# A change to a kernel

A Trainium2 kernel in raw Bass. Each change is traced through the code before it is run; then its result is given, and at the end why.

## The inputs

From the reference program:

~~~python
kernel_name = 'mk_seq_postln_d2_jaxref_r8_3eb1c5'
~~~

The reference program's inputs, by name, type and shape:

~~~text
L0_attn_x: float32 [16, 256, 128]
L0_attn_norm_scale: float32 [128]
L0_attn_wq: float32 [128, 16, 64]
L0_attn_wk: float32 [128, 16, 64]
L0_attn_wv: float32 [128, 16, 64]
L0_attn_w_out: float32 [16, 64, 128]
L0_attn_b_out: float32 [128]
L0_ffn_router_w: float32 [128, 8]
L0_ffn_router_b: float32 [8]
L0_ffn_sw1: float32 [128, 256]
L0_ffn_sb1: float32 [256]
L0_ffn_sw2: float32 [256, 128]
L0_ffn_sb2: float32 [128]
L0_ffn_rw1: float32 [8, 128, 256]
L0_ffn_rb1: float32 [8, 256]
L0_ffn_rw2: float32 [8, 256, 128]
L0_ffn_rb2: float32 [8, 128]
L1_attn_Wqkv: float32 [384, 128]
L1_attn_Wproj: float32 [128, 128]
L1_attn_bproj: float32 [128]
L1_ffn_router_w: float32 [8, 128]
L1_ffn_w1: float32 [8, 512, 128]
L1_ffn_w2: float32 [8, 128, 512]
~~~

## The kernel

This version passes the check below. Parts that the changes do not touch are left out, as marked.

~~~python
import concourse.bass as bass
from concourse import mybir
from contextlib import ExitStack
F32 = mybir.dt.float32
ALU = mybir.AluOpType
ACT = mybir.ActivationFunctionType
AX = mybir.AxisListType
P = 128
ROWS, S, D = 16, 256, 128
NT = S // P
H, DH = 16, 64
HP = H // 2
E = 8
HID0, HID1 = 256, 512
M0, M1 = HID0 // P, HID1 // P
NH1, DH1 = 16, 8
LN_EPS, RMS_EPS = 1e-5, 1e-6
FIRST, LAST = 2, ROWS - 2
FILL_B = {(0, 0): ["WT0"], (0, 1): ["D0p0", "D0p1"], (1, 0): ["D0p2"], (1, 1): ["D0p3", "D0base"],
          (2, 1): ["X2T"], (3, 0): ["LQ0", "LQ1"]}
FILL_C = {(2, 0): ["D1e0"], (2, 1): ["D1e1"], (3, 1): ["D1e2"], (4, 0): ["D1e3"], (5, 0): ["D1e4"],
          (6, 0): ["D1e5"]}
def fill_units(it, s, place):
    b, c = 1 <= it <= ROWS, 2 <= it <= ROWS + 1
    return (FILL_B.get((s, place), []) if b else []) + (FILL_C.get((s, place), []) if c else [])
def pe_units(it):
    a, b, c, nxt = it < ROWS, 1 <= it <= ROWS, 2 <= it <= ROWS + 1, it < ROWS - 1
    order = []
    rings = {"A": ["A0", "A1"], "F": ["F0", "F1"], "G": ["F0", "F1", "T0", "T1"]}
    turn = {k: 0 for k in rings}
    def put(ring, *names, on=True):
        for name in names if on else ():
            banks = rings.get(ring, [ring])
            order.append((name, banks[turn.get(ring, 0) % len(banks)]))
            if ring in turn:
                turn[ring] += 1
    put("A", "QK0", "V0", on=a)
    put("S0", "S0", on=a)
    put("S1", "S1", on=a)
    put("A", "QK1", "V1", "V2", "V3", on=a)
    for s in range(HP):
        put("S0", f"S{2 * s + 2}", on=a and s + 1 < HP)
        put("S1", f"S{2 * s + 3}", on=a and s + 1 < HP)
        put("A", f"O{s - 1}", on=a and s >= 1)
        put("F", *fill_units(it, s, 0))
        put("T0", f"T{2 * s}", on=a)
        put("T1", f"T{2 * s + 1}", on=a)
        put("A", f"QK{s + 2}", on=a and s + 2 < HP)
        put("F", *fill_units(it, s, 1))
    put("A", f"O{HP - 1}", on=a)
    put("F", "D1e6", on=c)
    put("A", "OUT", on=a)
    put("F", "D1e7", on=c)
    put("F", "AOT", "PROJ", on=b)
    put("A", "X1T", "R0", on=a)
    put("G", *[f"U0_{u}" for u in range(E + 1)], on=a)
    put("F", "X3T", "R1", on=b)
    put("G", *[f"U1_{u}" for u in range(2 * E - 4)], on=b)
    put("A", "HT", on=nxt)
    put("G", *[f"U1_{u}" for u in range(2 * E - 4, 2 * E)], on=b)
    return order
PRE = [("HT", "A0")]
BANKS = ["S0", "S1", "T0", "T1", "A0", "A1", "F0", "F1"]
def count_units(it):
    seen = {k: 0 for k in BANKS}
    for units in [PRE] + [pe_units(i) for i in range(it)]:
        for _, bank in units:
            seen[bank] += 1
    return seen
class Iteration:
    def __init__(self, it, step, banks):
        self.it, self.step, self.banks = it, step, banks
        self.a, self.b, self.c = it < ROWS, 1 <= it <= ROWS, 2 <= it <= ROWS + 1
        self.next = it < ROWS - 1
        seen, self.nth = count_units(it), {}
        self.per = {k: 0 for k in BANKS}
        for name, bank in pe_units(it):
            seen[bank] += 1
            self.per[bank] += 1
            self.nth[name] = (bank, seen[bank])
    def at(self, lag, per, k):
        return (self.it - lag) * per + k + self.step * per
    def fill(self, name, before=0):
        bank, n = self.nth[name]
        return self.banks[bank][1], n - before + self.step * self.per[bank]
    def drain(self, name, before=0):
        bank, n = self.nth[name]
        return self.banks[bank][2], n - before + self.step * self.per[bank]
    def bank(self, name):
        return self.banks[self.nth[name][0]][0]
class Before(Iteration):
    def __init__(self, banks):
        self.it, self.step, self.banks = -1, 0, banks
        self.a = self.b = self.c = False
        self.next = True
        self.nth, self.per = {"HT": ("A0", 1)}, {k: 0 for k in BANKS}
def transformer_blocks(nc, x_in, norm_scale, wq_in, wk_in, wv_in, wo_in, b_out_in,
# ... lines 98 to 100 left out
    with ctx:
        def sb(name, *shape):
            return ctx.enter_context(nc.sbuf_tensor(name, list(shape), F32))
        def sem(name):
            return ctx.enter_context(nc.semaphore(name))
        wq, wk, wv = (sb(n, P, H * DH) for n in ("wq", "wk", "wv"))
        wo = sb("wo", P, HP, D)
        nscale = sb("nscale", P, 1)
        b_out = sb("b_out", P, 1, D)
        bproj = sb("bproj", P, 1, D)
        router0 = sb("router0", P, E)
        router0_b = sb("router0_b", P, 1, E)
        router1 = sb("router1", P, E)
        up0 = sb("up0", P, E + 1, HID0)
        up0_b = sb("up0_b", P, E + 1, M0)
        down0 = sb("down0", P, E + 1, M0, D)
        down0_b = sb("down0_b", E + 1, D)
        wqkv1 = sb("wqkv1", P, 3 * D)
        wproj = sb("wproj", P, D)
        up1 = sb("up1", P, E, HID1)
        down1 = sb("down1", P, E, M1, D)
# ... lines 122 to 139 left out
        y1 = sb("y1", P, NT, D)
        x1 = sb("x1", P, NT, D)
        x1T = sb("x1T", P, S)
# ... lines 143 to 145 left out
        x2_plus = sb("x2_plus", P, NT, D)
# ... lines 147 to 156 left out
        aoT = sb("aoT", P, S)
        y3 = sb("y3", P, NT, D)
        x3 = sb("x3", P, NT, D)
        x3T = sb("x3T", P, S)
        hid1 = sb("hid1", P, E, M1, S)
        y4 = sb("y4", P, NT, D)
# ... lines 163 to 174 left out
        var_eps = [sb(f"var_eps{i}", P, NT) for i in range(4)]
        std_inv = [sb(f"std_inv{i}", P, NT) for i in range(4)]
        banks = {}
        for n in BANKS:
            t = ctx.enter_context(nc.psum_tensor(f"bank_{n}", [P, 512], F32))
            banks[n] = (t, sem(f"filled_{n}"), sem(f"drained_{n}"))
        w_loaded = sem("w_loaded")
        consts_ready = sem("consts_ready")
        wq_scaled = sem("wq_scaled")
        x_loaded = sem("x_loaded")
        sq_ready = sem("sq_ready")
        rms_ready = sem("rms_ready")
        h_ready = sem("h_ready")
        xplus_ready = sem("xplus_ready")
        probs_ready = sem("probs_ready")
        max_ready = sem("max_ready")
        stats_ready = [sem(f"stats_ready{i}") for i in range(4)]
        std_ready = [sem(f"std_ready{i}") for i in range(4)]
        ln_ready = [sem(f"ln_ready{i}") for i in range(4)]
        shifted_ready = [sem(f"shifted_ready{i}") for i in range(2)]
        rexp_ready = [sem(f"rexp_ready{i}") for i in range(2)]
        gates_ready = sem("gates_ready")
        x2plus_ready = sem("x2plus_ready")
        score_ready = sem("score_ready")
        exp1_ready = sem("exp1_ready")
        prod_ready = sem("prod_ready")
        pv1_ready = sem("pv1_ready")
        ao_ready = sem("ao_ready")
        stored = sem("stored")
        def run(eng, body, before=None):
            if before:
                before(Before(banks))
            for it in range(FIRST):
                body(Iteration(it, 0, banks))
            with eng.Fori(0, LAST - FIRST + 1) as step:
                body(Iteration(FIRST, step, banks))
            for it in range(LAST + 1, ROWS + 2):
                body(Iteration(it, 0, banks))
        def settled(eng, step):
            eng.drain()
        def head_pairs(t, hs):
            full = [P, hs.stop - hs.start, NH1, DH1]
            return (qkv1[:, t, hs, 0, :].rearrange("p h (a d) -> p h a d", a=1).broadcast_to(full),
                    qkv1[:, t, :, 1, :].rearrange("p (a g) d -> p a g d", a=1).broadcast_to(full))
        n_loads = [0]
        block = ctx.enter_context(nc.Block())
        @block.sync
        def _(sp):
            def load(dst, src):
                sp.dma_start(dst, src).then_inc(w_loaded, 16)
                n_loads[0] += 16
            def load_x(row):
                sp.dma_start(x_row[:], x_in[row, :, :].rearrange("(t p) d -> p t d", p=P)).then_inc(x_loaded, 16)
            def replicate(src, n):
                return bass.AP(src.tensor, src.offset, [[0, P], [1, n]])
            load_x(0)
            sp.dma_start(nscale[:], norm_scale.rearrange("(p a) -> p a", a=1)).then_inc(stored, 16)
            for dst, src in ((wv, wv_in), (wq, wq_in), (wk, wk_in)):
                load(dst[:], src.rearrange("d h e -> d (h e)"))
            load(wo[:], wo_in.rearrange("h e d -> (h e) d").rearrange("(s p) d -> p s d", p=P))
            load(b_out[:, 0, :], replicate(b_out_in, D))
            load(bproj[:, 0, :], replicate(bproj_in, D))
            load(router0_b[:, 0, :], replicate(router0_b_in, E))
            load(router0[:], router0_in)
            load(router1[:], router1_in)
            load(up0[:, 0:E, :], rw1_in.rearrange("e d h -> d e h"))
            load(up0[:, E, :], sw1_in)
            load(up0_b[:, 0:E, :], rb1_in)
            load(up0_b[:, E, :], sb1_in)
            load(down0[:, 0:E, :, :].rearrange("p e k d -> p (e k) d"), rw2_in.rearrange("e h d -> (e h) d").rearrange("(k p) d -> p k d", p=P))
            load(down0[:, E, :, :], sw2_in.rearrange("(k p) d -> p k d", p=P))
            load(down0_b[0:E, :], rb2_in)
            load(down0_b[E:E + 1, :], sb2_in.rearrange("(a d) -> a d", a=1))
            load(wqkv1[:], wqkv1_in)
            load(wproj[:], wproj_in)
            load(up1[:], w1_in)
            load(down1[:], w2_in)
            def body(v):
                if v.next:
                    sp.wait_ge(h_ready, v.at(0, 1, 1))
                    sp.wait_ge(xplus_ready, v.at(0, 1, 1))
                    load_x(v.it + 1 + v.step)
                if v.c:
                    sp.wait_ge(ln_ready[3], v.at(2, 1, 1))
                    sp.dma_start(out[v.it - 2 + v.step, :, :].rearrange("(t p) d -> p t d", p=P), x4[:]).then_inc(stored, 16)
            run(sp, body)
            sp.wait_ge(stored, 16 * (ROWS + 1))
        @block.gpsimd
        def _(pool):
            g = nc.gpsimd
            g.memset(ident[:], 0.0).then_inc(consts_ready, 1)
            pool.wait_ge(consts_ready, 1)
            g.affine_select(out=ident[:], in_=ident[:], compare_op=ALU.not_equal, fill=1.0, base=0,
                            pattern=[[-1, P]], channel_multiplier=1)
            g.memset(minus_half[:], -0.5)
            for i in range(2):
                g.memset(top2[i][:], -3.0e38)
                g.memset(gates[i][:, :, E:E + 1], 1.0)
            g.memset(ln_eps[:], LN_EPS)
            g.memset(rms_eps[:], RMS_EPS)
            g.memset(one_over_d[:], 1.0 / D).then_inc(consts_ready, 1)
            pool.wait_ge(consts_ready, 2)
            pool.wait_ge(w_loaded, n_loads[0])
            def inverse_std(v, i, lag):
                pool.wait_ge(stats_ready[i], v.at(lag, 1, 1))
                settled(pool, g.tensor_tensor(var_eps[i][:], mv[i][:, :, 1], ln_eps[:], ALU.add))
                g.tensor_tensor(std_inv[i][:], var_eps[i][:], minus_half[:], ALU.pow).then_inc(std_ready[i], 1)
            def rms(v):
                pool.wait_ge(sq_ready, v.at(-1, 1, 1))
                settled(pool, g.tensor_tensor(mean_sq[:], sum_sq[:], one_over_d[:], ALU.mult))
                settled(pool, g.tensor_tensor(mean_sq[:], mean_sq[:], rms_eps[:], ALU.add))
                g.tensor_tensor(rms_inv[:], mean_sq[:], minus_half[:], ALU.pow).then_inc(rms_ready, 1)
            def plus(v):
                pool.wait_ge(x_loaded, v.at(-1, 16, 16))
                if v.a:
                    pool.wait_ge(*v.drain("OUT"))
                g.tensor_tensor(x_plus[:], x_row[:], b_out[:, 0:1, :].broadcast_to([P, NT, D]), ALU.add).then_inc(xplus_ready, 1)
            def head_product(v):
                pool.wait_ge(*v.drain("LQ1"))
                for half in range(2):
                    hs = slice(half * 8, half * 8 + 8)
                    q, k = head_pairs(1, hs)
                    ins = g.tensor_tensor(prod[:, 1, hs], q, k, ALU.mult)
                ins.then_inc(prod_ready, 1)
            def value_product(v, t):
                pool.wait_ge(exp1_ready, v.at(1, NT, t + 1))
                for half in range(2):
                    hs = slice(half * 8, half * 8 + 8)
                    ins = g.tensor_tensor(
                        pv1[:, t, hs], exp1[:, t, hs].rearrange("p h (a g) -> p h a g", a=1).broadcast_to([P, 8, DH1, NH1]),
                        qkv1[:, t, :, 2, :].rearrange("p g (a d) -> p a d g", a=1).broadcast_to([P, 8, DH1, NH1]), ALU.mult)
                ins.then_inc(pv1_ready, 1)
            def body(v):
                if v.b:
                    inverse_std(v, 1, 1)
                    pool.wait_ge(ln_ready[1], v.at(1, 1, 1))
                    g.tensor_tensor(x2_plus[:], x2[:], bproj[:, 0:1, :].broadcast_to([P, NT, D]), ALU.add).then_inc(x2plus_ready, 1)
                    head_product(v)
                    value_product(v, 0)
                    value_product(v, 1)
                if v.a:
                    inverse_std(v, 0, 0)
                if v.c:
                    inverse_std(v, 3, 2)
                if v.b:
                    inverse_std(v, 2, 1)
                if v.next:
                    rms(v)
                    plus(v)
            def before(v):
                rms(v)
                plus(v)
            run(pool, body, before)
        @block.scalar
        def _(act):
            sc = nc.scalar
            act.wait_ge(w_loaded, n_loads[0])
            act.wait_ge(consts_ready, 2)
            sc.activation(wq[:], wq[:], ACT.Copy, scale=float(DH) ** -0.5).then_inc(wq_scaled, 1)
            def squares_of(v):
                act.wait_ge(x_loaded, v.at(-1, 16, 16))
                for t in range(NT):
                    ins = sc.activation(squares[:, t, :], x_row[:, t, :], ACT.Square, accum_out=sum_sq[:, t:t + 1])
                ins.then_inc(sq_ready, 1)
            def copy_out(v, name, dst, src):
                act.wait_ge(*v.fill(name))
                sc.activation(dst, src, ACT.Copy).then_inc(v.drain(name)[0], 1)
            def v_out(v, n):
                t, half = n // 2, n % 2
                copy_out(v, f"V{n}", values[:, t, half * 512:half * 512 + 512], v.bank(f"V{n}")[:, :])
            def o_out(v, s):
                copy_out(v, f"O{s}", oT[:, s, :], v.bank(f"O{s}")[:, 0:S])
            def qk_out(v, s):
                copy_out(v, f"QK{s}", qk[:, s % 2], v.bank(f"QK{s}")[:, :].rearrange("p (a n) -> p a n", a=2))
            def softmax_exp(v, h):
                act.wait_ge(max_ready, v.at(0, H, h + 1))
                for t in range(NT):
                    ins = sc.activation(probs[:, h // 2 % 2, h % 2, t, :], v.bank(f"S{h}")[:, t * S:(t + 1) * S], ACT.Exp,
                                        bias=neg_max[:, h, t:t + 1],
                                        accum_out=row_sum[:, h // 2 % 2, h % 2 * NT + t:h % 2 * NT + t + 1])
                ins.then_inc(v.drain(f"S{h}")[0], 1)
            def probsT_out(v, h):
                copy_out(v, f"T{h}", probsT[:, h % 2], v.bank(f"T{h}")[:, :].rearrange("p (k q) -> p k q", k=NT))
            def router_exp(v, i):
                lag = i + 1
                act.wait_ge(shifted_ready[i], v.at(lag, 1, 1))
                sc.activation(rexp[i][:], shifted[i][:], ACT.Exp).then_inc(rexp_ready[i], 1)
            def head_exp(v, t):
                act.wait_ge(score_ready, v.at(1, NT, t + 1))
                sc.activation(exp1[:, t], score1[:, t], ACT.Exp, scale=1.0 / 8.0).then_inc(exp1_ready, 1)
            def gelu0(v, u):
                act.wait_ge(*v.fill(f"U0_{u}"))
                for m in range(M0):
                    ins = sc.activation(hid0[:, u, m, :], v.bank(f"U0_{u}")[:, m * S:(m + 1) * S], ACT.Gelu,
                                        bias=up0_b[:, u, m:m + 1])
                ins.then_inc(v.drain(f"U0_{u}")[0], 1)
            def gelu1(v, u):
                act.wait_ge(*v.fill(f"U1_{u}"))
                e, m = u // 2, u % 2 * 2
                sc.activation(hid1[:, e, m:m + 2, :], v.bank(f"U1_{u}")[:, :].rearrange("p (m n) -> p m n", m=2),
                              ACT.Gelu).then_inc(v.drain(f"U1_{u}")[0], 1)
            def fill_out(v, s, place):
                for name in fill_units(v.it, s, place):
                    if name == "X2T":
                        copy_out(v, name, x2T[:], v.bank(name)[:, 0:S])
                    if name in ("LQ0", "LQ1"):
                        copy_out(v, name, qkv1[:, int(name[2])].rearrange("p h c d -> p (h c d)"), v.bank(name)[:, 0:3 * D])
            def body(v):
                if v.a:
                    qk_out(v, 0)
                if v.b:
                    router_exp(v, 0)
                if v.c:
                    router_exp(v, 1)
                if v.a:
                    v_out(v, 0)
                    qk_out(v, 1)
                    softmax_exp(v, 0)
                    softmax_exp(v, 1)
                    v_out(v, 2)
                for s in range(HP):
                    if v.a and s + 1 < HP:
                        softmax_exp(v, 2 * s + 2)
                        softmax_exp(v, 2 * s + 3)
                    if v.a and s >= 1:
                        o_out(v, s - 1)
                    fill_out(v, s, 0)
                    if v.a:
                        probsT_out(v, 2 * s)
                        probsT_out(v, 2 * s + 1)
                        if s + 2 < HP:
                            qk_out(v, s + 2)
                    fill_out(v, s, 1)
                    if v.b and s in (4, 5):
                        head_exp(v, s - 4)
                if v.a:
                    o_out(v, HP - 1)
                if v.b:
                    copy_out(v, "AOT", aoT[:], v.bank("AOT")[:, 0:S])
                if v.a:
                    for u in range(E + 1):
                        gelu0(v, u)
                if v.next:
                    squares_of(v)
                if v.b:
                    for u in range(2 * E):
                        gelu1(v, u)
            run(act, body, squares_of)
        @block.vector
        def _(dve):
            ve = nc.vector
            dve.wait_ge(w_loaded, n_loads[0])
            dve.wait_ge(stored, 16)
            dve.wait_ge(consts_ready, 2)
            def head_max(v, h):
                dve.wait_ge(*v.fill(f"S{h}"))
                ve.tensor_reduce(neg_max[:, h, :], v.bank(f"S{h}")[:, :].rearrange("p (t k) -> p t k", t=NT),
                                 AX.X, ALU.max, negate=True).then_inc(max_ready, 1)
            def normalise(v, s):
                for j in range(2):
                    dve.wait_ge(*v.drain(f"S{2 * s + j}"))
                settled(dve, ve.reciprocal(row_inv[:, s % 2, :], row_sum[:, s % 2, :]))
                for j in range(2):
                    for t in range(NT):
                        n = j * NT + t
                        ins = ve.tensor_scalar(probs[:, s % 2, j, t, :], probs[:, s % 2, j, t, :], row_inv[:, s % 2, n:n + 1],
                                               None, ALU.mult)
                    ins.then_inc(probs_ready, 1)
            def v_out(v, n):
                dve.wait_ge(*v.fill(f"V{n}"))
                ve.tensor_copy(values[:, n // 2, n % 2 * 512:n % 2 * 512 + 512], v.bank(f"V{n}")[:, :]).then_inc(v.drain(f"V{n}")[0], 1)
            def ln_stats(v, i, y, lag):
                for t in range(NT):
                    settled(dve, ve.bn_stats(stats[i][:, t, :], y[:, t, :]))
                for t in range(NT):
                    ins = ve.bn_aggr(mv[i][:, t, :], stats[i][:, t, :])
                ins.then_inc(stats_ready[i], 1)
            def ln_apply(v, i, y, dst, lag):
                dve.wait_ge(std_ready[i], v.at(lag, 1, 1))
                for t in range(NT):
                    ins = ve.tensor_scalar(dst[:, t, :], y[:, t, :], mv[i][:, t, 0:1], std_inv[i][:, t:t + 1],
                                           ALU.subtract, ALU.mult)
                ins.then_inc(ln_ready[i], 1)
            def route(v, i):
                for t in range(NT):
                    settled(dve, ve.max(top8[i][:, t, :], logits[i][:, t, :]))
                settled(dve, ve.tensor_copy(top2[i][:, :, 0:2], top8[i][:, :, 0:2]))
                for t in range(NT):
                    settled(dve, ve.match_replace(marked[i][:, t, :], top2[i][:, t, :], logits[i][:, t, :], -3.0e38))
                ve.tensor_tensor(shifted[i][:], logits[i][:], top8[i][:, :, 0:1].broadcast_to([P, NT, E]),
                                 ALU.subtract).then_inc(shifted_ready[i], 1)
                settled(dve, ve.tensor_tensor(marked[i][:], marked[i][:], logits[i][:], ALU.not_equal))
            def gate(v, i, lag):
                dve.wait_ge(rexp_ready[i], v.at(lag, 1, 1))
                settled(dve, ve.reduce_sum(rsum[i][:], rexp[i][:], AX.X))
                settled(dve, ve.reciprocal(rsum[i][:], rsum[i][:]))
                settled(dve, ve.tensor_tensor(marked[i][:], marked[i][:], rexp[i][:], ALU.mult))
                ins = ve.tensor_tensor(gates[i][:, :, 0:E], marked[i][:], rsum[i][:].rearrange("p (t a) -> p t a", a=1).broadcast_to([P, NT, E]),
                                       ALU.mult)
                if i == 0:
                    ins.then_inc(gates_ready, 1)
                settled(dve, ins)
            def mix(v, name, i, experts, acc, first):
                dve.wait_ge(*v.fill(name))
                y = v.bank(name)[:, 0:len(experts) * NT * D].rearrange("p (j t d) -> p j t d", j=len(experts), t=NT)
                for j, e in enumerate(experts):
                    src = first if e == 0 else acc
                    for t in range(NT):
                        ins = ve.scalar_tensor_tensor(acc[:, t, :], y[:, j, t, :], gates[i][:, t, e:e + 1], src[:, t, :],
                                                      ALU.mult, ALU.add)
                    if e == experts[-1]:
                        ins.then_inc(v.drain(name)[0], 1)
                    settled(dve, ins)
            def head_product(v):
                dve.wait_ge(*v.drain("LQ0"))
                q, k = head_pairs(0, slice(0, NH1))
                settled(dve, ve.tensor_tensor(prod[:, 0], q, k, ALU.mult))
            def head_scores(v, t):
                if t == 1:
                    dve.wait_ge(prod_ready, v.at(1, 1, 1))
                settled(dve, ve.reduce_sum(score1[:, t], prod[:, t], AX.X))
                settled(dve, ve.reduce_max(max1[:], score1[:, t], AX.X))
                ve.tensor_tensor(score1[:, t], score1[:, t], max1[:].rearrange("p (h a) -> p h a", a=1).broadcast_to([P, NH1, NH1]),
                                 ALU.subtract).then_inc(score_ready, 1)
            def head_mix(v, t):
                dve.wait_ge(exp1_ready, v.at(1, NT, t + 1))
                settled(dve, ve.reduce_sum(sum1[:], exp1[:, t], AX.X))
                settled(dve, ve.reciprocal(inv1[:], sum1[:]))
                dve.wait_ge(pv1_ready, v.at(1, NT, t + 1))
                settled(dve, ve.reduce_sum(ao[:, t], pv1[:, t], AX.X))
                ve.tensor_tensor(ao[:, t], ao[:, t], inv1[:].rearrange("p (h a) -> p h a", a=1).broadcast_to([P, NH1, DH1]),
                                 ALU.mult).then_inc(ao_ready, 1)
            def input_norm(v):
                dve.wait_ge(rms_ready, v.at(-1, 1, 1))
                dve.wait_ge(x_loaded, v.at(-1, 16, 16))
                for t in range(NT):
                    ins = ve.tensor_scalar(h_row[:, t, :], x_row[:, t, :], rms_inv[:, t:t + 1], None, ALU.mult)
                ins.then_inc(h_ready, 1)
                dve.wait_ge(*v.fill("HT"))
                ve.tensor_scalar(hT[:], v.bank("HT")[:, 0:S], nscale[:, 0:1], None, ALU.mult).then_inc(v.drain("HT")[0], 1)
            def residual(v, name, y, x):
                dve.wait_ge(*v.fill(name))
                ve.tensor_tensor(y[:], v.bank(name)[:, 0:NT * D].rearrange("p (t d) -> p t d", t=NT),
                                 x[:], ALU.add).then_inc(v.drain(name)[0], 1)
                dve.drain()
            def transposed_out(v, name, xT):
                dve.wait_ge(*v.fill(name))
                ve.tensor_copy(xT[:], v.bank(name)[:, 0:S]).then_inc(v.drain(name)[0], 1)
            def fill_out(v, s, place):
                for name in fill_units(v.it, s, place):
                    if name == "WT0":
                        dve.wait_ge(*v.fill("WT0"))
                        ve.tensor_copy(gates0T[:], v.bank("WT0")[0:E + 1, 0:S]).then_inc(v.drain("WT0")[0], 1)
                    if name[:3] == "D0p":
                        p = int(name[3:])
                        mix(v, name, 0, (2 * p, 2 * p + 1), y2, x1)
                    if name == "D0base":
                        residual(v, name, y2, y2)
                        ln_stats(v, 1, y2, 1)
                    if name[:3] == "D1e":
                        mix(v, name, 1, (int(name[3:]),), y4, x3)
            def body(v):
# ... lines 537 to 545 left out
                if v.c:
                    gate(v, 1, 2)
                for s in range(HP):
                    if v.a and s + 1 < HP:
                        head_max(v, 2 * s + 2)
                        head_max(v, 2 * s + 3)
                    if v.b and s == 2:
                        ln_apply(v, 1, y2, x2, 1)
                    fill_out(v, s, 0)
                    if v.b and s in (4, 5):
                        head_scores(v, s - 4)
                    if v.b and s in (6, 7):
                        head_mix(v, s - 6)
                    if v.a and s + 1 < HP:
                        normalise(v, s + 1)
                    fill_out(v, s, 1)
                    if v.b and s == 3:
                        head_product(v)
                if v.c:
                    mix(v, "D1e6", 1, (6,), y4, x3)
                if v.a:
                    dve.wait_ge(xplus_ready, v.at(0, 1, 1))
                    residual(v, "OUT", y1, x_plus)
                    ln_stats(v, 0, y1, 0)
                if v.c:
                    mix(v, "D1e7", 1, (7,), y4, x3)
                    ln_stats(v, 3, y4, 2)
                if v.a:
                    ln_apply(v, 0, y1, x1, 0)
                if v.b:
                    dve.wait_ge(x2plus_ready, v.at(1, 1, 1))
                    residual(v, "PROJ", y3, x2_plus)
                    ln_stats(v, 2, y3, 1)
                if v.a:
                    transposed_out(v, "X1T", x1T)
                    dve.wait_ge(*v.fill("R0"))
                    ve.tensor_tensor(logits[0][:], v.bank("R0")[:, 0:NT * E].rearrange("p (t e) -> p t e", t=NT),
                                     router0_b[:, 0:1, :].broadcast_to([P, NT, E]), ALU.add).then_inc(v.drain("R0")[0], 1)
                    dve.drain()
                if v.c:
                    dve.wait_ge(stored, v.at(2, 16, 16))
                    ln_apply(v, 3, y4, x4, 2)
                if v.b:
                    ln_apply(v, 2, y3, x3, 1)
                if v.a:
                    route(v, 0)
                if v.b:
                    transposed_out(v, "X3T", x3T)
                    dve.wait_ge(*v.fill("R1"))
                    ve.tensor_copy(logits[1][:], v.bank("R1")[:, 0:NT * E].rearrange("p (t e) -> p t e", t=NT)).then_inc(v.drain("R1")[0], 1)
                    dve.drain()
                    route(v, 1)
                if v.next:
                    input_norm(v)
            run(dve, body, input_norm)
        @block.tensor
        def _(pe):
            te = nc.tensor
            pe.wait_ge(consts_ready, 2)
            pe.wait_ge(w_loaded, n_loads[0])
            pe.wait_ge(wq_scaled, 1)
            def tokens(t):
                return slice(t * P, (t + 1) * P)
            def transpose_row(bank, src):
                for t in range(NT):
                    ins = te.transpose(bank[0:src.shape[2], tokens(t)], src[:, t, :], ident[:])
                return ins
            def wait_drained(v, name, source):
                if v.nth[source][0] != v.nth[name][0]:
                    pe.wait_ge(*v.drain(source))
            def unit(v, name):
                bank = v.bank(name)
                if name[0] == "V":
                    n = int(name[1:])
                    return te.matmul(bank[:, :], hT[:, tokens(n // 2)], wv[:, n % 2 * 512:n % 2 * 512 + 512], start=True, stop=True)
                if name[:2] == "QK":
                    s = int(name[2:])
                    if s == 0:
                        pe.wait_ge(*drained_ht(v))
                    te.matmul(bank[:, 0:S], wq[:, tokens(s)], hT[:], start=True, stop=True)
                    return te.matmul(bank[:, S:2 * S], wk[:, tokens(s)], hT[:], start=True, stop=True)
                if name[0] == "S":
                    h = int(name[1:])
                    s, r = h // 2, slice(h % 2 * DH, h % 2 * DH + DH)
                    wait_drained(v, name, f"QK{s}")
                    for t in range(NT):
                        ins = te.matmul(bank[:, t * S:(t + 1) * S], qk[r, s % 2, 0, tokens(t)], qk[r, s % 2, 1, :], start=True, stop=True)
                    return ins
                if name[0] == "T":
                    h = int(name[1:])
                    pe.wait_ge(probs_ready, v.at(0, H, h + 1))
                    for k in range(NT):
                        for t in range(NT):
                            ins = te.transpose(bank[:, k * S + t * P:k * S + (t + 1) * P], probs[:, h // 2 % 2, h % 2, t, tokens(k)], ident[:])
                    return ins
                if name == "OUT":
                    wait_drained(v, name, f"O{HP - 1}")
                    for t in range(NT):
                        for s in range(HP):
                            ins = te.matmul(bank[:, tokens(t)], oT[:, s, tokens(t)], wo[:, s, :], start=s == 0, stop=s == HP - 1)
                    return ins
                if name[0] == "O":
                    s = int(name[1:])
                    if s == 0:
                        for n in range(2, 4):
                            wait_drained(v, name, f"V{n}")
                    for j in range(2):
                        pe.wait_ge(*v.drain(f"T{2 * s + j}"))
                    for k in range(NT):
                        for j in range(2):
# ... lines 656 to 658 left out
                    return ins
                if name == "X1T":
                    pe.wait_ge(ln_ready[0], v.at(0, 1, 1))
                    return transpose_row(bank, x1)
                if name == "X2T":
                    pe.wait_ge(ln_ready[1], v.at(1, 1, 1))
                    return transpose_row(bank, x2)
                if name == "X3T":
                    pe.wait_ge(ln_ready[2], v.at(1, 1, 1))
                    return transpose_row(bank, x3)
                if name == "HT":
                    pe.wait_ge(h_ready, v.at(-1, 1, 1))
                    return transpose_row(bank, h_row)
                if name in ("R0", "R1"):
                    xT, w = ((x1T, router0), (x3T, router1))[int(name[1])]
                    wait_drained(v, name, "X1T" if name == "R0" else "X3T")
                    for t in range(NT):
                        ins = te.matmul(bank[:, t * E:(t + 1) * E], xT[:, tokens(t)], w[:], start=True, stop=True)
                    return ins
                if name == "WT0":
                    pe.wait_ge(gates_ready, v.at(1, 1, 1))
                    return transpose_row(bank, gates[0])
                if name[:3] == "U0_":
                    e = int(name[3:])
                    for m in range(M0):
                        ins = te.matmul(bank[:, m * S:(m + 1) * S], up0[:, e, tokens(m)], x1T[:], start=True, stop=True)
                    return ins
                if name[:3] == "U1_":
                    u = int(name[3:])
                    for m in range(2):
                        ins = te.matmul(bank[:, m * S:(m + 1) * S], up1[:, u // 2, tokens(u % 2 * 2 + m)], x3T[:], start=True, stop=True)
                    return ins
                if name == "D0base":
                    wait_drained(v, name, "WT0")
                    for t in range(NT):
                        for k in range(M0):
                            te.matmul(bank[:, tokens(t)], hid0[:, E, k, tokens(t)], down0[:, E, k, :], start=k == 0, stop=False)
                        ins = te.matmul(bank[:, tokens(t)], gates0T[:, tokens(t)], down0_b[:], start=False, stop=True)
                    return ins
                if name[:3] in ("D0p", "D1e"):
                    hid, down, m, n = ((hid0, down0, M0, 2), (hid1, down1, M1, 1))[int(name[1])]
                    for j in range(n):
                        e = n * int(name[3:]) + j
# ... lines 702 to 706 left out
                if name in ("LQ0", "LQ1"):
                    t = int(name[2])
                    wait_drained(v, name, "X2T")
                    return te.matmul(bank[:, 0:3 * D], x2T[:, tokens(t)], wqkv1[:], start=True, stop=True)
                if name == "AOT":
                    pe.wait_ge(ao_ready, v.at(1, NT, NT))
                    return transpose_row(bank, ao[:].rearrange("p t h d -> p t (h d)"))
                assert name == "PROJ"
                wait_drained(v, name, "AOT")
                for t in range(NT):
                    ins = te.matmul(bank[:, tokens(t)], aoT[:, tokens(t)], wproj[:], start=True, stop=True)
                return ins
            def drained_ht(v):
                if v.it == 0:
                    return banks["A0"][2], 1
                bank, n = Iteration(v.it - 1, v.step, banks).nth["HT"]
                return banks[bank][2], n + v.step * v.per[bank]
            def body(v):
                for name, bank in (pe_units(v.it) if v.it >= 0 else PRE):
                    free, count = v.drain(name, before=1)
                    if v.it > 0 or count:
                        pe.wait_ge(free, count)
                    unit(v, name).then_inc(v.fill(name)[0], 1)
            run(pe, body, body)
def kernel(**inputs):
# ... lines 732 to 750 left out
    args = [nc.dram_tensor(k, v.shape, mb.dt.from_np(v.dtype), kind="ExternalInput").ap() for k, v in arrays.items()]
    out = nc.dram_tensor("out", (16, 256, 128), mb.dt.from_np(np.dtype("float32")), kind="ExternalOutput").ap()
# ... lines 753 to 756 left out
~~~

## The check

Each version is built for the chip and then run in the instruction-level simulator with its race detector on. The run must end, and the outputs must be finite and agree with the reference within bounds. A version can fail by a data race, a semaphore race, a deadlock, NaN or inf, wrong values, a read of memory that it has not written, or a refusal by the build. The simulator fills memory that was never written with NaN and refuses most reads of bytes that still belong to an earlier tile.

## Change 1, to the kernel above

~~~diff
--- before.py
+++ after.py
@@ -16,10 +16,10 @@
 NH1, DH1 = 16, 8
 LN_EPS, RMS_EPS = 1e-5, 1e-6
 FIRST, LAST = 2, ROWS - 2
-FILL_B = {(0, 0): ["WT0"], (0, 1): ["D0p0", "D0p1"], (1, 0): ["D0p2"], (1, 1): ["D0p3", "D0base"],
-          (2, 1): ["X2T"], (3, 0): ["LQ0", "LQ1"]}
-FILL_C = {(2, 0): ["D1e0"], (2, 1): ["D1e1"], (3, 1): ["D1e2"], (4, 0): ["D1e3"], (5, 0): ["D1e4"],
-          (6, 0): ["D1e5"]}
+FILL_B = {(0, 0): ["WT0"], (0, 1): ["D0p0"], (1, 0): ["D0p1"], (1, 1): ["D0p2"],
+          (2, 0): ["D0p3", "D0base"], (3, 0): ["X2T"], (3, 1): ["LQ0", "LQ1"]}
+FILL_C = {(2, 1): ["D1e0"], (3, 0): ["D1e1"], (4, 0): ["D1e2"], (5, 0): ["D1e3"], (6, 0): ["D1e4"],
+          (7, 1): ["D1e5"]}
 def fill_units(it, s, place):
     b, c = 1 <= it <= ROWS, 2 <= it <= ROWS + 1
     return (FILL_B.get((s, place), []) if b else []) + (FILL_C.get((s, place), []) if c else [])
@@ -47,15 +47,20 @@
         put("T1", f"T{2 * s + 1}", on=a)
         put("A", f"QK{s + 2}", on=a and s + 2 < HP)
         put("F", *fill_units(it, s, 1))
-    put("A", f"O{HP - 1}", on=a)
-    put("F", "D1e6", on=c)
-    put("A", "OUT", on=a)
-    put("F", "D1e7", on=c)
-    put("F", "AOT", "PROJ", on=b)
-    put("A", "X1T", "R0", on=a)
-    put("G", *[f"U0_{u}" for u in range(E + 1)], on=a)
-    put("F", "X3T", "R1", on=b)
-    put("G", *[f"U1_{u}" for u in range(2 * E - 4)], on=b)
+    put("A", f"O{HP - 1}", "OUT", on=a)
+    put("F", "D1e6", "D1e7", on=c)
+    put("A", "X1T", on=a)
+    put("G", "U0_0", "U0_1", on=a)
+    put("A", "R0", on=a)
+    put("G", "U0_2", "U0_3", on=a)
+    put("G", "AOT", on=b)
+    put("G", "U0_4", on=a)
+    put("G", "PROJ", on=b)
+    put("G", "U0_5", "U0_6", "U0_7", on=a)
+    put("G", "X3T", on=b)
+    put("G", "U0_8", on=a)
+    put("G", "U1_0", "U1_1", "U1_2", "R1", on=b)
+    put("G", *[f"U1_{u}" for u in range(3, 2 * E - 4)], on=b)
     put("A", "HT", on=nxt)
     put("G", *[f"U1_{u}" for u in range(2 * E - 4, 2 * E)], on=b)
     return order
@@ -178,7 +183,7 @@
         for n in BANKS:
             t = ctx.enter_context(nc.psum_tensor(f"bank_{n}", [P, 512], F32))
             banks[n] = (t, sem(f"filled_{n}"), sem(f"drained_{n}"))
-        w_loaded = sem("w_loaded")
+        loaded = [sem(f"loaded{i}") for i in range(4)]
         consts_ready = sem("consts_ready")
         wq_scaled = sem("wq_scaled")
         x_loaded = sem("x_loaded")
@@ -216,39 +221,43 @@
             full = [P, hs.stop - hs.start, NH1, DH1]
             return (qkv1[:, t, hs, 0, :].rearrange("p h (a d) -> p h a d", a=1).broadcast_to(full),
                     qkv1[:, t, :, 1, :].rearrange("p (a g) d -> p a g d", a=1).broadcast_to(full))
-        n_loads = [0]
+        n_loads = [0] * 4
+        def wait_weights(eng, v, group):
+            first = {0: -1, 1: 0, 2: 1, 3: 1}[group]
+            if v.it == first:
+                eng.wait_ge(loaded[group], n_loads[group])
         block = ctx.enter_context(nc.Block())
         @block.sync
         def _(sp):
-            def load(dst, src):
-                sp.dma_start(dst, src).then_inc(w_loaded, 16)
-                n_loads[0] += 16
+            def load(group, dst, src):
+                sp.dma_start(dst, src).then_inc(loaded[group], 16)
+                n_loads[group] += 16
             def load_x(row):
                 sp.dma_start(x_row[:], x_in[row, :, :].rearrange("(t p) d -> p t d", p=P)).then_inc(x_loaded, 16)
             def replicate(src, n):
                 return bass.AP(src.tensor, src.offset, [[0, P], [1, n]])
             load_x(0)
             sp.dma_start(nscale[:], norm_scale.rearrange("(p a) -> p a", a=1)).then_inc(stored, 16)
-            for dst, src in ((wv, wv_in), (wq, wq_in), (wk, wk_in)):
-                load(dst[:], src.rearrange("d h e -> d (h e)"))
-            load(wo[:], wo_in.rearrange("h e d -> (h e) d").rearrange("(s p) d -> p s d", p=P))
-            load(b_out[:, 0, :], replicate(b_out_in, D))
-            load(bproj[:, 0, :], replicate(bproj_in, D))
-            load(router0_b[:, 0, :], replicate(router0_b_in, E))
-            load(router0[:], router0_in)
-            load(router1[:], router1_in)
-            load(up0[:, 0:E, :], rw1_in.rearrange("e d h -> d e h"))
-            load(up0[:, E, :], sw1_in)
-            load(up0_b[:, 0:E, :], rb1_in)
-            load(up0_b[:, E, :], sb1_in)
-            load(down0[:, 0:E, :, :].rearrange("p e k d -> p (e k) d"), rw2_in.rearrange("e h d -> (e h) d").rearrange("(k p) d -> p k d", p=P))
-            load(down0[:, E, :, :], sw2_in.rearrange("(k p) d -> p k d", p=P))
-            load(down0_b[0:E, :], rb2_in)
-            load(down0_b[E:E + 1, :], sb2_in.rearrange("(a d) -> a d", a=1))
-            load(wqkv1[:], wqkv1_in)
-            load(wproj[:], wproj_in)
-            load(up1[:], w1_in)
-            load(down1[:], w2_in)
+            for dst, src in ((wq, wq_in), (wk, wk_in), (wv, wv_in)):
+                load(0, dst[:], src.rearrange("d h e -> d (h e)"))
+            load(0, b_out[:, 0, :], replicate(b_out_in, D))
+            load(1, wo[:], wo_in.rearrange("h e d -> (h e) d").rearrange("(s p) d -> p s d", p=P))
+            load(1, router0_b[:, 0, :], replicate(router0_b_in, E))
+            load(1, router0[:], router0_in)
+            load(1, up0_b[:, 0:E, :], rb1_in)
+            load(1, up0_b[:, E, :], sb1_in)
+            load(1, up0[:, 0:E, :], rw1_in.rearrange("e d h -> d e h"))
+            load(1, up0[:, E, :], sw1_in)
+            load(2, down0[:, 0:E, :, :].rearrange("p e k d -> p (e k) d"), rw2_in.rearrange("e h d -> (e h) d").rearrange("(k p) d -> p k d", p=P))
+            load(2, down0[:, E, :, :], sw2_in.rearrange("(k p) d -> p k d", p=P))
+            load(2, down0_b[0:E, :], rb2_in)
+            load(2, down0_b[E:E + 1, :], sb2_in.rearrange("(a d) -> a d", a=1))
+            load(2, bproj[:, 0, :], replicate(bproj_in, D))
+            load(2, wqkv1[:], wqkv1_in)
+            load(2, wproj[:], wproj_in)
+            load(3, router1[:], router1_in)
+            load(3, up1[:], w1_in)
+            load(3, down1[:], w2_in)
             def body(v):
                 if v.next:
                     sp.wait_ge(h_ready, v.at(0, 1, 1))
@@ -274,7 +283,7 @@
             g.memset(rms_eps[:], RMS_EPS)
             g.memset(one_over_d[:], 1.0 / D).then_inc(consts_ready, 1)
             pool.wait_ge(consts_ready, 2)
-            pool.wait_ge(w_loaded, n_loads[0])
+            pool.wait_ge(loaded[0], n_loads[0])
             def inverse_std(v, i, lag):
                 pool.wait_ge(stats_ready[i], v.at(lag, 1, 1))
                 settled(pool, g.tensor_tensor(var_eps[i][:], mv[i][:, :, 1], ln_eps[:], ALU.add))
@@ -306,6 +315,7 @@
                 ins.then_inc(pv1_ready, 1)
             def body(v):
                 if v.b:
+                    wait_weights(pool, v, 2)
                     inverse_std(v, 1, 1)
                     pool.wait_ge(ln_ready[1], v.at(1, 1, 1))
                     g.tensor_tensor(x2_plus[:], x2[:], bproj[:, 0:1, :].broadcast_to([P, NT, D]), ALU.add).then_inc(x2plus_ready, 1)
@@ -328,8 +338,8 @@
         @block.scalar
         def _(act):
             sc = nc.scalar
-            act.wait_ge(w_loaded, n_loads[0])
             act.wait_ge(consts_ready, 2)
+            act.wait_ge(loaded[0], n_loads[0])
             sc.activation(wq[:], wq[:], ACT.Copy, scale=float(DH) ** -0.5).then_inc(wq_scaled, 1)
             def squares_of(v):
                 act.wait_ge(x_loaded, v.at(-1, 16, 16))
@@ -405,13 +415,12 @@
                         if s + 2 < HP:
                             qk_out(v, s + 2)
                     fill_out(v, s, 1)
-                    if v.b and s in (4, 5):
-                        head_exp(v, s - 4)
+                    if v.b and s in (5, 6):
+                        head_exp(v, s - 5)
                 if v.a:
                     o_out(v, HP - 1)
-                if v.b:
-                    copy_out(v, "AOT", aoT[:], v.bank("AOT")[:, 0:S])
-                if v.a:
+                if v.a:
+                    wait_weights(act, v, 1)
                     for u in range(E + 1):
                         gelu0(v, u)
                 if v.next:
@@ -423,7 +432,6 @@
         @block.vector
         def _(dve):
             ve = nc.vector
-            dve.wait_ge(w_loaded, n_loads[0])
             dve.wait_ge(stored, 16)
             dve.wait_ge(consts_ready, 2)
             def head_max(v, h):
@@ -549,35 +557,36 @@
                     if v.a and s + 1 < HP:
                         head_max(v, 2 * s + 2)
                         head_max(v, 2 * s + 3)
-                    if v.b and s == 2:
+                    if v.b and s == 3:
                         ln_apply(v, 1, y2, x2, 1)
                     fill_out(v, s, 0)
-                    if v.b and s in (4, 5):
-                        head_scores(v, s - 4)
-                    if v.b and s in (6, 7):
-                        head_mix(v, s - 6)
+                    if v.b and s == 4:
+                        head_product(v)
+                    if v.b and s in (5, 6):
+                        head_scores(v, s - 5)
                     if v.a and s + 1 < HP:
                         normalise(v, s + 1)
+                    if v.b and s == 7:
+                        head_mix(v, 0)
                     fill_out(v, s, 1)
-                    if v.b and s == 3:
-                        head_product(v)
-                if v.c:
-                    mix(v, "D1e6", 1, (6,), y4, x3)
                 if v.a:
                     dve.wait_ge(xplus_ready, v.at(0, 1, 1))
                     residual(v, "OUT", y1, x_plus)
                     ln_stats(v, 0, y1, 0)
                 if v.c:
+                    mix(v, "D1e6", 1, (6,), y4, x3)
+                if v.a:
+                    ln_apply(v, 0, y1, x1, 0)
+                if v.c:
                     mix(v, "D1e7", 1, (7,), y4, x3)
+                if v.a:
+                    transposed_out(v, "X1T", x1T)
+                if v.c:
                     ln_stats(v, 3, y4, 2)
-                if v.a:
-                    ln_apply(v, 0, y1, x1, 0)
                 if v.b:
-                    dve.wait_ge(x2plus_ready, v.at(1, 1, 1))
-                    residual(v, "PROJ", y3, x2_plus)
-                    ln_stats(v, 2, y3, 1)
-                if v.a:
-                    transposed_out(v, "X1T", x1T)
+                    head_mix(v, 1)
+                if v.a:
+                    wait_weights(dve, v, 1)
                     dve.wait_ge(*v.fill("R0"))
                     ve.tensor_tensor(logits[0][:], v.bank("R0")[:, 0:NT * E].rearrange("p (t e) -> p t e", t=NT),
                                      router0_b[:, 0:1, :].broadcast_to([P, NT, E]), ALU.add).then_inc(v.drain("R0")[0], 1)
@@ -586,10 +595,14 @@
                     dve.wait_ge(stored, v.at(2, 16, 16))
                     ln_apply(v, 3, y4, x4, 2)
                 if v.b:
-                    ln_apply(v, 2, y3, x3, 1)
+                    transposed_out(v, "AOT", aoT)
+                    dve.wait_ge(x2plus_ready, v.at(1, 1, 1))
+                    residual(v, "PROJ", y3, x2_plus)
+                    ln_stats(v, 2, y3, 1)
                 if v.a:
                     route(v, 0)
                 if v.b:
+                    ln_apply(v, 2, y3, x3, 1)
                     transposed_out(v, "X3T", x3T)
                     dve.wait_ge(*v.fill("R1"))
                     ve.tensor_copy(logits[1][:], v.bank("R1")[:, 0:NT * E].rearrange("p (t e) -> p t e", t=NT)).then_inc(v.drain("R1")[0], 1)
@@ -602,8 +615,6 @@
         def _(pe):
             te = nc.tensor
             pe.wait_ge(consts_ready, 2)
-            pe.wait_ge(w_loaded, n_loads[0])
-            pe.wait_ge(wq_scaled, 1)
             def tokens(t):
                 return slice(t * P, (t + 1) * P)
             def transpose_row(bank, src):
@@ -622,6 +633,9 @@
                     s = int(name[2:])
                     if s == 0:
                         pe.wait_ge(*drained_ht(v))
+                        if v.it == 0:
+                            pe.wait_ge(loaded[0], n_loads[0])
+                            pe.wait_ge(wq_scaled, 1)
                     te.matmul(bank[:, 0:S], wq[:, tokens(s)], hT[:], start=True, stop=True)
                     return te.matmul(bank[:, S:2 * S], wk[:, tokens(s)], hT[:], start=True, stop=True)
                 if name[0] == "S":
@@ -639,9 +653,16 @@
                             ins = te.transpose(bank[:, k * S + t * P:k * S + (t + 1) * P], probs[:, h // 2 % 2, h % 2, t, tokens(k)], ident[:])
                     return ins
                 if name == "OUT":
-                    wait_drained(v, name, f"O{HP - 1}")
+                    wait_weights(pe, v, 1)
+                if name == "D0p0":
+                    wait_weights(pe, v, 2)
+                if name == "X3T":
+                    wait_weights(pe, v, 3)
+                if name == "OUT":
                     for t in range(NT):
                         for s in range(HP):
+                            if t == 0 and s == HP - 1:
+                                wait_drained(v, name, f"O{s}")
                             ins = te.matmul(bank[:, tokens(t)], oT[:, s, tokens(t)], wo[:, s, :], start=s == 0, stop=s == HP - 1)
                     return ins
                 if name[0] == "O":
@@ -671,7 +692,6 @@
                     return transpose_row(bank, h_row)
                 if name in ("R0", "R1"):
                     xT, w = ((x1T, router0), (x3T, router1))[int(name[1])]
-                    wait_drained(v, name, "X1T" if name == "R0" else "X3T")
                     for t in range(NT):
                         ins = te.matmul(bank[:, t * E:(t + 1) * E], xT[:, tokens(t)], w[:], start=True, stop=True)
                     return ins
@@ -680,11 +700,15 @@
                     return transpose_row(bank, gates[0])
                 if name[:3] == "U0_":
                     e = int(name[3:])
+                    if e == 0:
+                        wait_drained(v, name, "X1T")
                     for m in range(M0):
                         ins = te.matmul(bank[:, m * S:(m + 1) * S], up0[:, e, tokens(m)], x1T[:], start=True, stop=True)
                     return ins
                 if name[:3] == "U1_":
                     u = int(name[3:])
+                    if u == 0:
+                        wait_drained(v, name, "X3T")
                     for m in range(2):
                         ins = te.matmul(bank[:, m * S:(m + 1) * S], up1[:, u // 2, tokens(u % 2 * 2 + m)], x3T[:], start=True, stop=True)
                     return ins
~~~

### Trace

**1. Hunks in diff order.**
- Fill tables: D0p/D0base, X2T, LQ and D1e units move to other (s, place) slots.
- `pe_units` tail: OUT before D1e6/D1e7; AOT, PROJ, X3T, R1 join ring G among the U0 units.
- `w_loaded` becomes `loaded[0..3]`, with `wait_weights` at it 0 or 1.
- Sync: loads grouped and reordered.
- Pool: waits for group 0 at the start, for group 2 at it 1.
- ACT: group 1 before gelu0; head_exp at s 5, 6; AOT copy removed.
- DVE: start wait removed; ln_apply 1, head_product, head_scores, head_mix and the tail move; AOT copied here.
- PE: weight waits move; OUT waits for O7 late; R0/R1 waits move to U0_0/U1_0.

**2. Does every weight reader wait for its own group?** Each semaphore is waited at its full total, so partial DMA counts cannot satisfy it.
- Group 0: ACT waits before scaling wq; PE at QK0 of it 0 waits `loaded[0]` and `wq_scaled`, and V0 follows QK0. Pool waits before reading `b_out`.
- Group 1: PE waits at OUT (wo), ahead of router0 and up0; ACT before `up0_b`; DVE before `router0_b`.
- Group 2: PE at D0p0 of it 1, ahead of down0_b, wqkv1, wproj; Pool before bproj.
- Group 3: PE at X3T of it 1, ahead of up1, router1; down1 is read from it 2.

Its 0 and 1 are unrolled before the loop, so each wait is emitted once. The PRE unit HT uses `h_row` and `ident` only, and DVE still waits `stored` 16 for nscale. The printed DVE code has no other weight operand; part of DVE `body` is left out.

**3. Bank sequence, full iteration (its 2 to 15).** Ring F: WT0 F0, D0p0 F1, D0p1 F0, D0p2 F1, D0p3 F0, D0base F1, D1e0 F0, X2T F1, D1e1 F0, LQ0 F1, LQ1 F0, D1e2 F1, D1e3 F0, D1e4 F1, D1e5 F0, D1e6 F1, D1e7 F0.
Ring G: U0_0..3 on F0, F1, T0, T1; AOT F0, U0_4 F1, PROJ T0, U0_5 T1, U0_6 F0, U0_7 F1, X3T T0, U0_8 T1, U1_0 F0, U1_1 F1, U1_2 T0, R1 T1, U1_3 F0, and on to U1_15 F0.

LQ0 shares F1 with X2T, so `wait_drained` skips. The body's `v.drain(name, before=1)` for LQ0 is exactly X2T's drain. At it 1 there is no D1e: X2T is F0, LQ0 F1, and the wait is emitted. Closed both ways.

**4. Can mixed ACT and DVE increments of one drained semaphore race?** AOT's drain moves to DVE and its ACT copy is deleted, so it still has one drain. PE fills unit n+1 of a bank only after waiting for drain n, so successive increments are ordered whichever engine makes them. Per-iteration counts for its 2 to 14 are equal (`nxt` is true for all), so the stepped counts hold.

**5. Is x1T complete before R0, whose wait is gone?** PE issues U0_0 first; `wait_drained(v, name, "X1T")` has A1 against F0, so it waits. R0 follows. For x3T, U1_0 precedes R1: X3T T0 against U1_0 F0, or at it 16 T0 against T1. Both differ, so the wait is emitted. PROJ against AOT: T0/F0, or F1/F0 at it 16; emitted.

**6. OUT's late wait.** Ring A gives O6 A0, O7 A1, OUT A0. The bank wait covers O6; ACT's drains come in its FIFO order, so O0 to O6 are written. O7 is waited before the t = 0, s = 7 matmul, the first to read `oT[:, 7]`. The accumulation group stays open across the wait, but no other matmul is issued to that bank.

**7. Is hid0/hid1 written before PE reads it?** At it 0, U0_8 lands on F0; WT0 of it 1 waits for that drain, and ACT's order covers the other eight. Later U0_8 is on T1 and R1 waits for it. U1_15 on F0 is waited by WT0 next iteration. At it 16, U1_15 is on T1 and it 17 uses no T bank. D1e0 on F0 waits for U1_12, enough for hid1[0]; D1e1 for U1_13. D1e7 needs U1_14 and U1_15: DVE's `gate(v, 1, 2)` waits `rexp_ready[1]`, which ACT raises after gelu1 of it 16; DVE then drains D1e0, which D1e2 waits for. Ordered by that chain; lines of `unit` are left out, but this does not need them.

**8. Deadlock, middle iteration.** At s = 3 PE holds at X2T for `ln_ready[1]`. DVE has S8, S9 already filled, and ln_apply 1 waits only on Pool, whose inverse_std 1 comes first in its body after D0base's stats at (2,0). ACT copies X2T before probsT 6, 7, matching PE. LQ1 needs D1e1 drained, which DVE does after ln_apply.
At s = 5, 6 ACT's head_exp waits for scores that DVE issues before normalise; Pool's product needs only LQ1. head_mix(0) at s = 7 then has exp1 and pv1 available.

**9. Deadlock, tail.** DVE: OUT, D1e6, ln_apply 0, D1e7, X1T, head_mix(1), R0, AOT, PROJ, X3T, R1. PE issues these in an agreeing order (ln_ready[0] precedes X1T). Could Pool block ln_apply 0? It must finish value_product(1), which needs exp1 from ACT's s = 6, not a later DVE step. inverse_std 0, 3, 2 match DVE's stats order.
ACT's gelu0 4 sits behind AOT, which needs ao_ready; DVE reaches it through R0, already issued. X3T's T0 needs PROJ drained; R1's T1 needs gelu0 8. squares_of then waits for an x load released by earlier h_ready and xplus_ready. No cycle. Its 16 and 17 drop units without changing the relative order.

**10. Reuse and same-engine reads.** Old aoT is read by PROJ, and DVE waited for that fill. ao is rewritten after DVE waited AOT's fill. x1T is rewritten after the next X1T fill, behind all U0 and R0 in PE's in-order completion, as the Trainium skill's TensorE page states. qkv1 and pv1 reuse passes through the next `ln_ready[1]` and Pool's std, after the old Pool products. head_product ends with a drain before head_scores(0); mix drains y4 before ln_stats 3; residual drains y3 and y1. The VectorE page's warning on read-after-write is met in these moved pairs.

**11. Operands.** AOT's copy is VectorE reading one fp32 PSUM input into SBUF, legal. Only semaphores are added, no memory.

**12. Weighing.** No fault survives. The riskiest access is PE reading x1T for R0 without its own wait; U0_0's `wait_drained(v, name, "X1T")` closes it. The left-out lines leave some doubt. The forecast is a pass.

Verdict before the run: it passes the check (chance of passing: 87 in 100).

### Result

The version passed the check.

## Why change 1 passed

A near version read memory that it had not written, or went out of bounds:

~~~text
RuntimeError: Attempt to read data for sbuf tensor x1T (id: 47) accessed memory that's uninitialized
~~~

From that version to this one:

~~~diff
--- before.py
+++ after.py
@@ -693,5 +693,4 @@
                 if name in ("R0", "R1"):
                     xT, w = ((x1T, router0), (x3T, router1))[int(name[1])]
-                    wait_drained(v, name, "X1T" if name == "R0" else "X3T")
                     for t in range(NT):
                         ins = te.matmul(bank[:, t * E:(t + 1) * E], xT[:, tokens(t)], w[:], start=True, stop=True)
@@ -702,4 +701,6 @@
                 if name[:3] == "U0_":
                     e = int(name[3:])
+                    if e == 0:
+                        wait_drained(v, name, "X1T")
                     for m in range(M0):
                         ins = te.matmul(bank[:, m * S:(m + 1) * S], up0[:, e, tokens(m)], x1T[:], start=True, stop=True)
@@ -707,4 +708,6 @@
                 if name[:3] == "U1_":
                     u = int(name[3:])
+                    if u == 0:
+                        wait_drained(v, name, "X3T")
                     for m in range(2):
                         ins = te.matmul(bank[:, m * S:(m + 1) * S], up1[:, u // 2, tokens(u % 2 * 2 + m)], x3T[:], start=True, stop=True)
~~~

The new `pe_units` order puts `put("G", "U0_0", "U0_1", on=a)` ahead of `put("A", "R0", on=a)`, so U0_0 becomes the first reader of `x1T`. DVE writes that buffer in `transposed_out(v, "X1T", x1T)`. X1T's transpose only fills its bank, so PE must still wait for DVE's copy.

In the near version the first wait on that copy stood in the R0 branch, after U0_0 and U0_1 had been issued. In iteration 0, U0_0 is the first unit on F0. Its drain count is 0, and `if v.it > 0 or count` emits no wait. It could read `x1T` before any write, which fits the message "sbuf tensor x1T (id: 47) accessed memory that's uninitialized". The message does not name the reader; U0_0 is the likely one.

The passing version has `if e == 0:` with `wait_drained(v, name, "X1T")`. X1T is on A1 and U0_0 on F0, so the wait is emitted. The other U0 units and R0 follow on PE's queue, behind that wait. The U1 change does the same for `x3T`: U1_0 to U1_2 precede R1, and the banks are T0 against F0, or T0 against T1 in iteration 16. What the near version would do there was not run.

The deciding rule comes from the code and the message: on its own engine, a wait protects only instructions queued behind it.

The trace in hindsight. The forecast was right. Step 5 decided it: it took U0_0 as the first reader and found the wait emitted, with A1 against F0; step 12 named the same line. Recounting the ring F and ring G banks gives the trace's numbers.

Step 9 has one false sentence: "DVE reaches it through R0, already issued", said of `ao_ready`. `head_mix(v, 1)` raises `ao_ready` and stands before `dve.wait_ge(*v.fill("R0"))`, so R0 is not needed for it. The conclusion of no cycle stands. Step 1 also misplaces R1: it joins ring G after U1_2, among the U1 units and not the U0 units, and D0p0 keeps its slot (0, 1). Step 3 lists the order correctly, so nothing rests on this.

The pass settles the left-out lines of `body` and `unit` for this simulator run, which steps 2 and 7 noted. It settles nothing about the chip.

To carry over. When units are reordered on an engine's queue, find the new first reader of each buffer and check that the wait for its writer stands before that reader, not at the old one.
